# A change to a kernel

A Trainium2 kernel in raw Bass. Each change is traced through the code before it is run; then its result is given, and at the end why.

## The inputs

From the reference program:

~~~python
kernel_name = 'mk_conv_seq_d2_conv_nchw1024_r2_0e93b4'
~~~

The reference program's inputs, by name, type and shape:

~~~text
x: float32 [16, 512, 32, 32]
L0_conv_w1: float32 [32, 64, 144]
L0_conv_b1: float32 [2048]
L0_conv_w2: float32 [32, 16, 64]
L0_conv_b2: float32 [512]
L1_conv_theta_w: float32 [128, 512]
L1_conv_theta_b: float32 [128]
L1_conv_phi_w: float32 [128, 512]
L1_conv_phi_b: float32 [128]
L1_conv_g_w: float32 [128, 512]
L1_conv_g_b: float32 [128]
L1_conv_w_w: float32 [512, 128]
L1_conv_w_b: float32 [512]
L1_conv_bn_gamma: float32 [512]
L1_conv_bn_beta: float32 [512]
L1_conv_bn_mean: float32 [512]
L1_conv_bn_var: float32 [512]
~~~

## The kernel

This version passes the check below.

~~~python
import concourse.bass as bass
from concourse import mybir
from contextlib import ExitStack
F32 = mybir.dt.float32
F32R = mybir.dt.float32r
ALU = mybir.AluOpType
ACT = mybir.ActivationFunctionType
AX = mybir.AxisListType
P = 128
BATCH, CHANNELS, SIDE = 16, 512, 32
PIXELS = SIDE * SIDE
PITCH = SIDE + 2
PADDED = PITCH * PITCH
BLOCKS = CHANNELS // P
HALF = PIXELS // 2
HALF_ROWS = SIDE // 2
HIDDEN, MODEL_CH, WINDOW = 64, 16, 144
MODELS = 32
GROUPS = BLOCKS
PAIRS = 4
SLOTS = 2 * GROUPS
GROUP_CHUNKS = 9
SHIFTS = [(0, 0)] + [(r, c) for r in (-1, 0, 1) for c in (-1, 0, 1) if (r, c) != (0, 0)]
QBLOCKS = PIXELS // P
QUARTER = 2 * P
QUARTERS = PIXELS // QUARTER
ROWS_HELD = 4
ARRIVAL = (1, 3, 0, 2)
BY_VECTOR = 2
BN_EPS = 1e-5
def conv_attention(nc, x, w1_rows, w2_t, proj_t, ww, per_channel, out):
    with ExitStack() as ctx:
        def sb(name, shape, dt=F32):
            return ctx.enter_context(nc.sbuf_tensor(name, shape, dt))
        def sem(name):
            return ctx.enter_context(nc.semaphore(name))
        xp = sb("xp", [P, BLOCKS, PADDED])
        xp_hi = sb("xp_hi", [P, BLOCKS, PADDED], F32R)
        xp_lo = sb("xp_lo", [P, BLOCKS, PADDED], F32R)
        x1 = sb("x1", [P, BLOCKS, PIXELS])
        x1_hi = sb("x1_hi", [P, BLOCKS, PIXELS], F32R)
        x1_lo = sb("x1_lo", [P, BLOCKS, PIXELS], F32R)
        hidden = sb("hidden", [P, PAIRS, HALF])
        w_first = sb("w_first", [P, GROUPS, PAIRS, HIDDEN])
        w_last = sb("w_last", [P, GROUPS, PAIRS, HIDDEN])
        w_mid_hi = sb("w_mid_hi", [P, GROUPS, PAIRS, P], F32R)
        w_mid_lo = sb("w_mid_lo", [P, GROUPS, PAIRS, P], F32R)
        w2s = sb("w2s", [P, GROUPS * PAIRS, 2 * MODEL_CH])
        wp_hi = sb("wp_hi", [P, 3, BLOCKS, P], F32R)
        wp_lo = sb("wp_lo", [P, 3, BLOCKS, P], F32R)
        ww_hi = sb("ww_hi", [P, CHANNELS], F32R)
        ww_lo = sb("ww_lo", [P, CHANNELS], F32R)
        tp_hi = sb("tp_hi", [P, 2, PIXELS], F32R)
        tp_lo = sb("tp_lo", [P, 2, PIXELS], F32R)
        g_hi = sb("g_hi", [P, QBLOCKS, P], F32R)
        g_lo = sb("g_lo", [P, QBLOCKS, P], F32R)
        probs = sb("probs", [P, 2, PIXELS])
        pt_hi = sb("pt_hi", [P, QBLOCKS, QUARTER], F32R)
        pt_lo = sb("pt_lo", [P, QBLOCKS, QUARTER], F32R)
        y_hi = sb("y_hi", [P, QUARTER], F32R)
        y_lo = sb("y_lo", [P, QUARTER], F32R)
        ident = sb("ident", [P, P])
        columns = sb("columns", [P, per_channel.shape[1]])
        b1s, b2s, pbs = columns[:, 0:16], columns[:, 16:20], columns[:, 20:23]
        bn = columns[:, 23:43].rearrange("p (v k) -> p v k", v=5)
        inv = sb("inv", [P, BLOCKS])
        shift = sb("shift", [P, BLOCKS])
        bn_a = sb("bn_a", [P, BLOCKS])
        bn_b = sb("bn_b", [P, BLOCKS])
        neg_max = sb("neg_max", [P, 2])
        row_sum = sb("row_sum", [P, ROWS_HELD])
        row_inv = sb("row_inv", [P, ROWS_HELD])
        hidden_halves = hidden[:, :, :].rearrange("p q n -> p (q n)").rearrange("p (s n) -> p s n", s=2)
        softmax_rows = [probs[:, 0, :], probs[:, 1, :], hidden_halves[:, 0, :], hidden_halves[:, 1, :]]
        g_t = hidden_halves[:, 1, :]
        def stage(n, a):
            whole = isinstance(n, int) and n == 0
            return softmax_rows[a if whole else min(a, 2)]
        mid_raw = x1[:, 0:2, :].rearrange("p k n -> p (k n)").rearrange("p (g q m) -> p g q m", g=GROUPS, q=PAIRS)
        wp_raw = x1[:, 2:4, :].rearrange("p k n -> p (k n)")[:, 0:3 * BLOCKS * P].rearrange(
            "p (w k o) -> p w k o", w=3, k=BLOCKS)
        ww_raw = x1[:, 3, PIXELS - BLOCKS * P:PIXELS].rearrange("p (k o) -> p k o", k=BLOCKS)
        ps = ctx.enter_context(nc.psum_tensor("ps", [P, 8, HALF], F32))
        BANK_T, BANK_Y, BANK_DX = 4, 6, 7
        def y_bank(j):
            return BANK_Y + j % 2
        def z_bank(j, v):
            return y_bank(j + 1 - v)
        score_banks = [ps[:, 0:2, :], ps[:, 2:4, :]]
        def padded(t, k):
            return t[:, k, :].rearrange("p (h w) -> p h w", w=PITCH)
        padded_all = xp[:, :, :].rearrange("p k (h w) -> p k h w", w=PITCH)
        def shifted(t, chunk, half):
            dr, dc = SHIFTS[chunk // BLOCKS]
            r0 = 1 + dr + HALF_ROWS * half
            return padded(t, chunk % BLOCKS)[:, r0:r0 + HALF_ROWS, 1 + dc:1 + dc + SIDE]
        def inside(t, k):
            return padded(t, k)[:, 1:1 + SIDE, 1:1 + SIDE]
        w_mid_loaded = sem("w_mid_loaded")
        w_l0_loaded = sem("w_l0_loaded")
        w_l1_loaded = sem("w_l1_loaded")
        borders_zero = sem("borders_zero")
        w_mid_zero = sem("w_mid_zero")
        weights_zero = sem("weights_zero")
        ident_zero = sem("ident_zero")
        ident_ready = sem("ident_ready")
        w_mid_rounded = sem("w_mid_rounded")
        w_mid_split = sem("w_mid_split")
        wp_rounded = sem("wp_rounded")
        wp_split = sem("wp_split")
        bn_step = sem("bn_step")
        var_ready = sem("var_ready")
        std_ready = sem("std_ready")
        ww_scaled = sem("ww_scaled")
        ww_transposed = sem("ww_transposed")
        ww_rounded = sem("ww_rounded")
        ww_split = sem("ww_split")
        x_loaded = [sem(f"x_loaded_{a}") for a in range(BLOCKS)]
        xp_copied = sem("xp_copied")
        xp_rounded = sem("xp_rounded")
        xp_split_odd = sem("xp_split_odd")
        xp_split_even = sem("xp_split_even")
        hidden_summed = sem("hidden_summed")
        hidden_ready = sem("hidden_ready")
        dx_summed = sem("dx_summed")
        x1_ready = sem("x1_ready")
        x1_rounded = sem("x1_rounded")
        x1_split = sem("x1_split")
        projected = sem("projected")
        proj_biased = sem("proj_biased")
        tp_split = sem("tp_split")
        scored = sem("scored")
        max_found = sem("max_found")
        exp_done = sem("exp_done")
        inv_done = sem("inv_done")
        normalized = sem("normalized")
        transposed = sem("transposed")
        t_rounded = sem("t_rounded")
        t_split = sem("t_split")
        y_summed = sem("y_summed")
        y_rounded = sem("y_rounded")
        y_split = sem("y_split")
        z_summed = sem("z_summed")
        out_added = sem("out_added")
        stored = [sem("stored_0"), sem("stored_1")]
        TH, PH, G = 0, 1, 2
        PROJECTIONS = [(0, TH, 4), (0, PH, 5), (1, PH, 4), (0, G, 5), (1, G, 4), (1, TH, 6)]
        TP_ORDER = [p[:2] for p in PROJECTIONS if p[1] != G]
        def proj_step(half, w):
            return [p[:2] for p in PROJECTIONS].index((half, w))
        T_PER = 2 * (QBLOCKS + 1)
        block = ctx.enter_context(nc.Block())
        @block.sync
        def _(sp):
            def load_x(n, a):
                k = ARRIVAL[a]
                sp.dma_start(stage(n, a), x[n, k * P:(k + 1) * P, :]).then_inc(x_loaded[a], 16)
            def load_first_blocks(n):
                sp.wait_ge(transposed, (n - 1) * T_PER)
                load_x(n, 0)
                load_x(n, 1)
            def store_quarter(n, j):
                sp.wait_ge(out_added, n * 8 + 2 * j + 2)
                sp.dma_start(out[n, :, j * QUARTER:(j + 1) * QUARTER].rearrange("(k p) n -> p k n", p=P),
                             x1[:, :, j * QUARTER:(j + 1) * QUARTER]).then_inc(stored[j // 2], 16)
            def batch(n, has_next, has_second):
                if has_next:
                    sp.wait_ge(dx_summed, n * SLOTS + SLOTS)
                    load_x(n + 1, 2)
                    sp.wait_ge(xp_copied, (n + 1) * BLOCKS + 3)
                    load_x(n + 1, 3)
                for j in range(QUARTERS):
                    store_quarter(n, j)
                if has_second:
                    load_first_blocks(n + 2)
            load_x(0, 0)
            load_x(0, 1)
            rows = w1_rows.rearrange("(g r) d -> r g d", g=GROUPS)
            sp.wait_ge(w_mid_zero, 1)
            for q in range(PAIRS):
                at, cut = 2 * P * q, 32 * q + 16
                sp.dma_start(mid_raw[0:cut, :, q, 0:HIDDEN], rows[at + P:at + P + cut]).then_inc(w_mid_loaded, 16)
                sp.dma_start(mid_raw[cut:P, :, q, HIDDEN:P], rows[at + P + cut:at + 2 * P]).then_inc(w_mid_loaded, 16)
            load_x(0, 2)
            load_x(0, 3)
            sp.wait_ge(weights_zero, 1)
            for q in range(PAIRS):
                at = 2 * P * q
                sp.dma_start(w_first[32 * q:P, :, q, :], rows[at + 32 * q:at + P]).then_inc(w_l0_loaded, 16)
                sp.dma_start(w_last[0:32 * q + 32, :, q, :],
                             rows[at + 2 * P:at + 2 * P + 32 * q + 32]).then_inc(w_l0_loaded, 16)
            for half in range(2):
                sp.dma_start(w2s[half * HIDDEN:(half + 1) * HIDDEN, :, half * MODEL_CH:(half + 1) * MODEL_CH],
                             w2_t[half].rearrange("m d c -> d m c")).then_inc(w_l0_loaded, 16)
            sp.dma_start(columns[:, :], per_channel).then_inc(w_l0_loaded, 16)
            for w in range(3):
                sp.dma_start(wp_raw[:, w, :, :], proj_t[w].rearrange("(k p) o -> p k o", p=P)).then_inc(w_l1_loaded, 16)
            sp.dma_start(ww_raw, ww.rearrange("(k p) o -> p k o", p=P)).then_inc(w_l1_loaded, 16)
            sp.wait_ge(xp_copied, 2)
            load_x(1, 0)
            load_x(1, 1)
            with sp.Fori(0, BATCH - 2) as n:
                batch(n, True, True)
            batch(BATCH - 2, True, False)
            batch(BATCH - 1, False, False)
            for s in stored:
                sp.wait_ge(s, 16 * 2 * BATCH)
        W_MID_DMAS, W_L0_DMAS, W_L1_DMAS = 2 * PAIRS, 2 * PAIRS + 3, 4
        @block.tensor
        def _(pe):
            mm = nc.tensor.matmul
            def hidden_mid(n, s, q):
                half, grp = divmod(s, GROUPS)
                chunk = GROUP_CHUNKS * grp + 2 * q + 1
                if s > 0:
                    pe.wait_ge(hidden_ready, (n * SLOTS + s - 1) * PAIRS + q + 1)
                elif q < 2:
                    pe.wait_ge(xp_split_odd, n * BY_VECTOR + q + 1)
                if s == 1 and q == 0:
                    pe.wait_ge(xp_split_even, (n + 1) * (BLOCKS - BY_VECTOR))
                mid_hi, mid_lo = w_mid_hi[:, grp, q, :], w_mid_lo[:, grp, q, :]
                for i, (w, image) in enumerate(((mid_hi, xp_hi), (mid_hi, xp_lo), (mid_lo, xp_hi))):
                    mm(ps[:, q, :], w, shifted(image, chunk, half), start=(i == 0), stop=False, skip_group_check=True)
            def hidden_ends(n, s, q):
                half, grp = divmod(s, GROUPS)
                chunk = GROUP_CHUNKS * grp + 2 * q
                if s == 0 and q == 0:
                    pe.wait_ge(xp_copied, (n + 1) * BLOCKS)
                mm(ps[0:HIDDEN, q, :], w_first[:, grp, q, :], shifted(xp, chunk, half), start=False, stop=True,
                   skip_group_check=True)
                mm(ps[HIDDEN:P, q, :], w_last[:, grp, q, :], shifted(xp, chunk + 2, half), start=False, stop=True,
                   skip_group_check=True).then_inc(hidden_summed, 1)
            def dx(n, s):
                pe.wait_ge(hidden_ready, n * SLOTS * PAIRS + (s + 1) * PAIRS)
                if s > 0:
                    pe.wait_ge(x1_ready, n * SLOTS + s)
                elif not (isinstance(n, int) and n == 0):
                    pe.wait_ge(out_added, n * 8)
                for q in range(PAIRS):
                    last = mm(ps[32 * q:32 * q + 32, BANK_DX, :], w2s[:, (s % GROUPS) * PAIRS + q, :],
                              hidden[:, q, :], start=True, stop=True)
                last.then_inc(dx_summed, 1)
            def project(n, half, w):
                step = proj_step(half, w)
                bank = ps[:, PROJECTIONS[step][2], :]
                if step in (0, 2):
                    pe.wait_ge(x1_split, n * SLOTS + GROUPS * (half + 1))
                if 2 <= step < 5:
                    pe.wait_ge(tp_split, n * 4 + step - 1)
                cols = slice(half * HALF, (half + 1) * HALF)
                for k in range(BLOCKS):
                    mm(bank, wp_hi[:, w, k, :], x1_hi[:, k, cols], start=(k == 0), stop=False)
                    mm(bank, wp_hi[:, w, k, :], x1_lo[:, k, cols], start=False, stop=False)
                    last = mm(bank, wp_lo[:, w, k, :], x1_hi[:, k, cols], start=False, stop=(k == BLOCKS - 1))
                last.then_inc(projected, 1)
            def scores(n, i):
                if i == 0:
                    pe.wait_ge(tp_split, n * 4 + 3)
                if i == QBLOCKS // 2:
                    pe.wait_ge(tp_split, n * 4 + 4)
                if i >= 2:
                    pe.wait_ge(exp_done, n * QBLOCKS + i - 1)
                rows = slice(i * P, (i + 1) * P)
                for half in range(2):
                    bank, cols = ps[:, 2 * (i % 2) + half, :], slice(half * HALF, (half + 1) * HALF)
                    mm(bank, tp_hi[:, TH, rows], tp_hi[:, PH, cols], start=True, stop=False)
                    mm(bank, tp_hi[:, TH, rows], tp_lo[:, PH, cols], start=False, stop=False)
                    last = mm(bank, tp_lo[:, TH, rows], tp_hi[:, PH, cols], start=False, stop=True)
                last.then_inc(scored, 1)
            def transpose(n, tau):
                for u in range(2):
                    if tau == 0:
                        src = g_t
                        if u == 0:
                            pe.wait_ge(proj_biased, n * 6 + 5)
                    else:
                        if u == 0:
                            pe.wait_ge(normalized, n * QBLOCKS + tau)
                        pe.wait_ge(t_split, n * T_PER + 2 * (tau - 1) + u + 1)
                        src = softmax_rows[(tau - 1) % ROWS_HELD]
                    for v in range(4):
                        c = (4 * u + v) * P
                        last = nc.tensor.transpose(ps[:, BANK_T + u, v * P:(v + 1) * P], src[:, c:c + P], ident[:, :])
                    last.then_inc(transposed, 1)
            def attend(n, j):
                if j > 0:
                    pe.wait_ge(out_added, n * 8 + 2 * j - 1)
                bank = ps[:, y_bank(j), 0:QUARTER]
                for m in range(QBLOCKS):
                    if m % 4 == 0:
                        pe.wait_ge(t_split, n * T_PER + 2 * (2 * j + 2) + m // 4 + 1)
                    mm(bank, g_hi[:, m, :], pt_hi[:, m, :], start=(m == 0), stop=False)
                    mm(bank, g_hi[:, m, :], pt_lo[:, m, :], start=False, stop=False)
                    last = mm(bank, g_lo[:, m, :], pt_hi[:, m, :], start=False, stop=(m == QBLOCKS - 1))
                last.then_inc(y_summed, 1)
            def output(n, j, v):
                if v == 0:
                    pe.wait_ge(y_rounded, n * QUARTERS + j + 1)
                    if j > 0:
                        pe.wait_ge(out_added, n * 8 + 2 * j)
                places = [ps[:, z_bank(j, v), e * QUARTER:(e + 1) * QUARTER] for e in range(2)]
                for e in range(2):
                    c = slice((2 * v + e) * P, (2 * v + e + 1) * P)
                    mm(places[e], ww_hi[:, c], y_hi[:, :], start=(e == 0), stop=False, skip_group_check=True)
                    mm(places[e], ww_lo[:, c], y_hi[:, :], start=False, stop=False, skip_group_check=True)
                if v == 0:
                    pe.wait_ge(y_split, n * QUARTERS + j + 1)
                for e in range(2):
                    c = slice((2 * v + e) * P, (2 * v + e + 1) * P)
                    last = mm(places[e], ww_hi[:, c], y_lo[:, :], start=False, stop=True, skip_group_check=True)
                last.then_inc(z_summed, 1)
            def image_slot(n, s):
                for q in range(PAIRS):
                    hidden_mid(n, s, q)
                hidden_ends(n, s, 0)
                dx(n, s - 1)
                for q in range(1, PAIRS):
                    hidden_ends(n, s, q)
            def batch(n, has_next):
                project(n, 0, TH)
                dx(n, SLOTS - 1)
                project(n, 0, PH)
                project(n, 1, PH)
                project(n, 0, G)
                scores(n, 0)
                project(n, 1, G)
                scores(n, 1)
                transpose(n, 0)
                for i in range(QBLOCKS):
                    j = i // 2
                    if i % 2 == 0:
                        if i + 2 < QBLOCKS:
                            scores(n, i + 2)
                        elif has_next:
                            hidden_mid(n + 1, 0, 0)
                            hidden_mid(n + 1, 0, 1)
                        if j > 0:
                            attend(n, j - 1)
                        transpose(n, i + 1)
                        if i == 0:
                            project(n, 1, TH)
                    else:
                        if j > 0:
                            output(n, j - 1, 0)
                        if i + 2 < QBLOCKS:
                            scores(n, i + 2)
                        elif has_next:
                            hidden_mid(n + 1, 0, 2)
                            hidden_mid(n + 1, 0, 3)
                        transpose(n, i + 1)
                        if j > 0:
                            output(n, j - 1, 1)
                if has_next:
                    hidden_ends(n + 1, 0, 0)
                    hidden_ends(n + 1, 0, 1)
                attend(n, QUARTERS - 1)
                if has_next:
                    hidden_ends(n + 1, 0, 2)
                    hidden_ends(n + 1, 0, 3)
                output(n, QUARTERS - 1, 0)
                output(n, QUARTERS - 1, 1)
                if has_next:
                    for s in range(1, SLOTS):
                        image_slot(n + 1, s)
            pe.wait_ge(w_mid_split, 1)
            for q in range(PAIRS):
                hidden_mid(0, 0, q)
            pe.wait_ge(w_l0_loaded, 16 * W_L0_DMAS)
            for q in range(PAIRS):
                hidden_ends(0, 0, q)
            for s in range(1, GROUPS):
                pe.wait_ge(w_mid_split, s + 1)
                image_slot(0, s)
            pe.wait_ge(ident_ready, 1)
            pe.wait_ge(ww_scaled, BLOCKS)
            for k in range(BLOCKS):
                last = nc.tensor.transpose(ps[:, BANK_Y, k * P:(k + 1) * P], ww_raw[:, k, :], ident[:, :])
            last.then_inc(ww_transposed, 1)
            for s in range(GROUPS, SLOTS):
                image_slot(0, s)
            pe.wait_ge(wp_split, 1)
            pe.wait_ge(ww_split, 1)
            with pe.Fori(0, BATCH - 1) as n:
                batch(n, True)
            batch(BATCH - 1, False)
        @block.scalar
        def _(act):
            activation = nc.scalar.activation
            def relu(n, s, q):
                act.wait_ge(hidden_summed, n * SLOTS * PAIRS + s * PAIRS + q + 1)
                if q == 0 and s > 0:
                    act.wait_ge(dx_summed, n * SLOTS + s)
                grp = s % GROUPS
                activation(hidden[:, q, :], ps[:, q, :], ACT.Relu,
                           bias=b1s[:, grp * PAIRS + q:grp * PAIRS + q + 1]).then_inc(hidden_ready, 1)
            def round_x1(n, s):
                half, grp = divmod(s, GROUPS)
                act.wait_ge(x1_ready, n * SLOTS + s + 1)
                cols = slice(half * HALF, (half + 1) * HALF)
                nc.scalar.copy(x1_hi[:, grp, cols], x1[:, grp, cols]).then_inc(x1_rounded, 1)
            def bias_projection(n, half, w):
                step = proj_step(half, w)
                act.wait_ge(projected, n * 6 + step + 1)
                cols = slice(half * HALF, (half + 1) * HALF)
                if w == G:
                    act.wait_ge(dx_summed, n * SLOTS + SLOTS)
                dst = g_t[:, cols] if w == G else tp_hi[:, w, cols]
                activation(dst, ps[:, PROJECTIONS[step][2], :], ACT.Identity,
                           bias=pbs[:, w:w + 1]).then_inc(proj_biased, 1)
            def exp_rows(n, i):
                act.wait_ge(max_found, n * QBLOCKS + i + 1)
                if i < 3:
                    act.wait_ge(xp_copied, last_x_copied(n, i))
                else:
                    act.wait_ge(transposed, n * T_PER + 2 * (i - ROWS_HELD) + 4)
                e = slice(i % ROWS_HELD, i % ROWS_HELD + 1)
                activation(softmax_rows[i % ROWS_HELD], score_banks[i % 2], ACT.Exp,
                           bias=neg_max[:, i % 2:i % 2 + 1], accum_out=row_sum[:, e]).then_inc(exp_done, 1)
            def last_x_copied(n, i):
                if isinstance(n, int) and n == BATCH - 1:
                    return BATCH * BLOCKS
                return (n + 1) * BLOCKS + (i + 1 if i < 2 else BLOCKS)
            def round_transposed(n, tau):
                for u in range(2):
                    act.wait_ge(transposed, n * T_PER + 2 * tau + u + 1)
                    src = ps[:, BANK_T + u, :].rearrange("p (m n) -> p m n", m=4)
                    if tau == 0:
                        dst = g_hi[:, 4 * u:4 * u + 4, :]
                    else:
                        if u == 0 and tau >= 3 and tau % 2 == 1:
                            act.wait_ge(y_summed, n * QUARTERS + (tau - 1) // 2)
                        c = (tau - 1) % 2 * P
                        dst = pt_hi[:, 4 * u:4 * u + 4, c:c + P]
                    nc.scalar.copy(dst, src).then_inc(t_rounded, 1)
            def round_y(n, j):
                act.wait_ge(y_summed, n * QUARTERS + j + 1)
                if j > 0:
                    act.wait_ge(z_summed, n * 8 + 2 * j)
                nc.scalar.copy(y_hi[:, :], ps[:, y_bank(j), 0:QUARTER]).then_inc(y_rounded, 1)
            def round_image(n, a):
                act.wait_ge(xp_copied, n * BLOCKS + a + 1)
                nc.scalar.copy(xp_hi[:, ARRIVAL[a], :], xp[:, ARRIVAL[a], :]).then_inc(xp_rounded, 1)
            def image_slot(n, s):
                relu(n, s, 0)
                round_x1(n, s - 1)
                for q in range(1, PAIRS):
                    relu(n, s, q)
            def batch(n, has_next):
                bias_projection(n, 0, TH)
                round_x1(n, SLOTS - 1)
                bias_projection(n, 0, PH)
                if has_next:
                    round_image(n + 1, 0)
                bias_projection(n, 1, PH)
                if has_next:
                    round_image(n + 1, 1)
                bias_projection(n, 0, G)
                if has_next:
                    round_image(n + 1, 2)
                bias_projection(n, 1, G)
                exp_rows(n, 0)
                round_transposed(n, 0)
                exp_rows(n, 1)
                exp_rows(n, 2)
                for i in range(QBLOCKS):
                    j = i // 2
                    if i % 2 == 0 and j > 0:
                        if i + 2 < QBLOCKS:
                            exp_rows(n, i + 2)
                        round_y(n, j - 1)
                        round_transposed(n, i + 1)
                    else:
                        round_transposed(n, i + 1)
                        if i == 0:
                            bias_projection(n, 1, TH)
                        if 2 < i + 2 < QBLOCKS:
                            exp_rows(n, i + 2)
                    if i == 6 and has_next:
                        round_image(n + 1, 3)
                if has_next:
                    relu(n + 1, 0, 0)
                    relu(n + 1, 0, 1)
                round_y(n, QUARTERS - 1)
                if has_next:
                    relu(n + 1, 0, 2)
                    relu(n + 1, 0, 3)
                    for s in range(1, SLOTS):
                        image_slot(n + 1, s)
            round_image(0, 0)
            act.wait_ge(w_mid_loaded, 16 * W_MID_DMAS)
            for grp in range(GROUPS):
                nc.scalar.copy(w_mid_hi[:, grp, :, :], mid_raw[:, grp, :, :]).then_inc(w_mid_rounded, 1)
                if grp < BLOCKS - 1:
                    round_image(0, grp + 1)
            act.wait_ge(w_l0_loaded, 16 * W_L0_DMAS)
            for q in range(PAIRS):
                relu(0, 0, q)
            act.wait_ge(w_l1_loaded, 16 * W_L1_DMAS)
            nc.scalar.copy(wp_hi[:, :, :, :], wp_raw).then_inc(wp_rounded, 1)
            act.wait_ge(var_ready, 1)
            nc.scalar.sqrt(bn_b[:, :], bn_a[:, :]).then_inc(std_ready, 1)
            nc.scalar.preload_act_table(ACT.Exp)
            for s in range(1, GROUPS):
                image_slot(0, s)
            act.wait_ge(ww_transposed, 1)
            nc.scalar.copy(ww_hi[:, :], ps[:, BANK_Y, :]).then_inc(ww_rounded, 1)
            for s in range(GROUPS, SLOTS):
                image_slot(0, s)
            with act.Fori(0, BATCH - 1) as n:
                batch(n, True)
            batch(BATCH - 1, False)
        @block.vector
        def _(dve):
            stt = nc.vector.scalar_tensor_tensor
            def sum_x1(n, s):
                half, grp = divmod(s, GROUPS)
                dve.wait_ge(dx_summed, n * SLOTS + s + 1)
                image = inside(xp, grp)[:, half * HALF_ROWS:(half + 1) * HALF_ROWS, :]
                stt(out=x1[:, grp, half * HALF:(half + 1) * HALF].rearrange("p (h w) -> p h w", w=SIDE),
                    in0=ps[:, BANK_DX, :].rearrange("p (h w) -> p h w", w=SIDE), scalar=b2s[:, grp:grp + 1],
                    in1=image, op0=ALU.add, op1=ALU.add).then_inc(x1_ready, 1)
            def split_x1(n, s):
                half, grp = divmod(s, GROUPS)
                cols = slice(half * HALF, (half + 1) * HALF)
                dve.wait_ge(x1_rounded, n * SLOTS + s + 1)
                nc.vector.tensor_tensor(x1_lo[:, grp, cols], x1[:, grp, cols], x1_hi[:, grp, cols].bitcast(F32),
                                        ALU.subtract).then_inc(x1_split, 1)
            def split_projection(n, half, w):
                step = proj_step(half, w)
                dve.wait_ge(proj_biased, n * 6 + step + 1)
                cols = slice(half * HALF, (half + 1) * HALF)
                stt(out=tp_lo[:, w, cols], in0=ps[:, PROJECTIONS[step][2], :], scalar=pbs[:, w:w + 1],
                    in1=tp_hi[:, w, cols].bitcast(F32), op0=ALU.add, op1=ALU.subtract).then_inc(tp_split, 1)
            def copy_image(n, a):
                dve.wait_ge(x_loaded[a], (n + 1) * 16)
                nc.vector.tensor_copy(inside(xp, ARRIVAL[a]), stage(n, a).rearrange("p (h w) -> p h w", w=SIDE)
                                      ).then_inc(xp_copied, 1)
            def split_image(n, a):
                k = ARRIVAL[a]
                dve.wait_ge(xp_rounded, n * BLOCKS + a + 1)
                nc.vector.tensor_tensor(xp_lo[:, k, :], xp[:, k, :], xp_hi[:, k, :].bitcast(F32),
                                        ALU.subtract).then_inc(xp_split_odd, 1)
            def find_max(n, i):
                dve.wait_ge(scored, n * QBLOCKS + i + 1)
                nc.vector.tensor_reduce(neg_max[:, i % 2:i % 2 + 1], score_banks[i % 2], op=ALU.max, axis=AX.XY,
                                        negate=True).then_inc(max_found, 1)
            def invert_sum(n, i):
                e = slice(i % ROWS_HELD, i % ROWS_HELD + 1)
                dve.wait_ge(exp_done, n * QBLOCKS + i + 1)
                nc.vector.reciprocal(row_inv[:, e], row_sum[:, e]).then_inc(inv_done, 1)
            def split_transposed(n, tau):
                for u in range(2):
                    dve.wait_ge(t_rounded, n * T_PER + 2 * tau + u + 1)
                    src = ps[:, BANK_T + u, :].rearrange("p (m n) -> p m n", m=4)
                    if tau == 0:
                        hi, lo = (t[:, 4 * u:4 * u + 4, :] for t in (g_hi, g_lo))
                    else:
                        c = (tau - 1) % 2 * P
                        hi, lo = (t[:, 4 * u:4 * u + 4, c:c + P] for t in (pt_hi, pt_lo))
                    nc.vector.tensor_tensor(lo, src, hi.bitcast(F32), ALU.subtract).then_inc(t_split, 1)
            def split_y(n, j):
                dve.wait_ge(y_rounded, n * QUARTERS + j + 1)
                nc.vector.tensor_tensor(y_lo[:, :], ps[:, y_bank(j), 0:QUARTER], y_hi[:, :].bitcast(F32),
                                        ALU.subtract).then_inc(y_split, 1)
            def add_out(n, j, v):
                dve.wait_ge(z_summed, n * 8 + 2 * j + v + 1)
                for e in range(2):
                    k = 2 * v + e
                    place = x1[:, k, j * QUARTER:(j + 1) * QUARTER]
                    last = stt(out=place, in0=ps[:, z_bank(j, v), e * QUARTER:(e + 1) * QUARTER],
                               scalar=shift[:, k:k + 1], in1=place, op0=ALU.add, op1=ALU.add)
                last.then_inc(out_added, 1)
            def batch(n, has_next):
                split_projection(n, 0, TH)
                sum_x1(n, SLOTS - 1)
                split_x1(n, SLOTS - 1)
                if has_next:
                    dve.wait_ge(hidden_summed, (n + 1) * SLOTS * PAIRS)
                    copy_image(n + 1, 0)
                split_projection(n, 0, PH)
                if has_next:
                    copy_image(n + 1, 1)
                    split_image(n + 1, 0)
                    copy_image(n + 1, 2)
                split_projection(n, 1, PH)
                if has_next:
                    split_image(n + 1, 1)
                    copy_image(n + 1, 3)
                find_max(n, 0)
                invert_sum(n, 0)
                find_max(n, 1)
                split_transposed(n, 0)
                find_max(n, 2)
                invert_sum(n, 1)
                split_transposed(n, 1)
                split_projection(n, 1, TH)
                for i in range(1, QBLOCKS):
                    j = i // 2
                    if i + 1 < QBLOCKS:
                        invert_sum(n, i + 1)
                    if i % 2 == 1 and j > 0:
                        add_out(n, j - 1, 0)
                    if i + 2 < QBLOCKS:
                        find_max(n, i + 2)
                    if i % 2 == 0 and j > 0:
                        split_y(n, j - 1)
                    split_transposed(n, i + 1)
                    if i % 2 == 1 and j > 0:
                        add_out(n, j - 1, 1)
                split_y(n, QUARTERS - 1)
                add_out(n, QUARTERS - 1, 0)
                add_out(n, QUARTERS - 1, 1)
                if has_next:
                    dve.wait_ge(stored[0], (n + 1) * 32)
                    for s in range(GROUPS):
                        sum_x1(n + 1, s)
                        split_x1(n + 1, s)
                    dve.wait_ge(stored[1], (n + 1) * 32)
                    for s in range(GROUPS, SLOTS - 1):
                        sum_x1(n + 1, s)
                        split_x1(n + 1, s)
            nc.vector.memset(mid_raw, 0.0).then_inc(w_mid_zero, 1)
            dve.wait_ge(borders_zero, 1)
            copy_image(0, 0)
            copy_image(0, 1)
            split_image(0, 0)
            def split_w_mid(grp):
                dve.wait_ge(w_mid_rounded, grp + 1)
                nc.vector.tensor_tensor(w_mid_lo[:, grp, :, :], mid_raw[:, grp, :, :],
                                        w_mid_hi[:, grp, :, :].bitcast(F32), ALU.subtract).then_inc(w_mid_split, 1)
            split_w_mid(0)
            split_image(0, 1)
            copy_image(0, 2)
            copy_image(0, 3)
            for grp in range(1, GROUPS):
                split_w_mid(grp)
            dve.wait_ge(wp_rounded, 1)
            nc.vector.tensor_tensor(wp_lo[:, :, :, :], wp_raw, wp_hi[:, :, :, :].bitcast(F32),
                                    ALU.subtract).then_inc(wp_split, 1)
            steps = [0]
            def chain(instruction):
                steps[0] += 1
                instruction.then_inc(bn_step, 1)
                dve.wait_ge(bn_step, steps[0])
            WB, GAMMA, BETA, MEAN, VAR = range(5)
            tt, ts = nc.vector.tensor_tensor, nc.vector.tensor_scalar
            dve.wait_ge(w_l0_loaded, 16 * W_L0_DMAS)
            dve.wait_ge(w_l1_loaded, 16 * W_L1_DMAS)
            ts(bn_a[:, :], bn[:, VAR, :], BN_EPS, None, ALU.add).then_inc(var_ready, 1)
            dve.wait_ge(std_ready, 1)
            chain(nc.vector.reciprocal(inv[:, :], bn_b[:, :]))
            chain(tt(bn_b[:, :], inv[:, :], inv[:, :], ALU.mult))
            chain(tt(bn_b[:, :], bn_b[:, :], bn_a[:, :], ALU.mult))
            chain(ts(bn_b[:, :], bn_b[:, :], -0.5, 1.5, ALU.mult, ALU.add))
            chain(tt(inv[:, :], inv[:, :], bn_b[:, :], ALU.mult))
            chain(tt(inv[:, :], inv[:, :], bn[:, GAMMA, :], ALU.mult))
            chain(tt(shift[:, :], bn[:, WB, :], bn[:, MEAN, :], ALU.subtract))
            chain(tt(shift[:, :], shift[:, :], inv[:, :], ALU.mult))
            chain(tt(shift[:, :], shift[:, :], bn[:, BETA, :], ALU.add))
            for k in range(BLOCKS):
                ts(ww_raw[:, k, :], ww_raw[:, k, :], inv[:, k:k + 1], None, ALU.mult).then_inc(ww_scaled, 1)
            for s in range(GROUPS - 1):
                sum_x1(0, s)
                split_x1(0, s)
            dve.wait_ge(ww_rounded, 1)
            tt(ww_lo[:, :], ps[:, BANK_Y, :], ww_hi[:, :].bitcast(F32), ALU.subtract).then_inc(ww_split, 1)
            for s in range(GROUPS - 1, SLOTS - 1):
                sum_x1(0, s)
                split_x1(0, s)
            with dve.Fori(0, BATCH - 1) as n:
                batch(n, True)
            batch(BATCH - 1, False)
        @block.gpsimd
        def _(pool):
            def normalize(n, i):
                pool.wait_ge(inv_done, n * QBLOCKS + i + 1)
                rows, e = softmax_rows[i % ROWS_HELD], slice(i % ROWS_HELD, i % ROWS_HELD + 1)
                nc.gpsimd.tensor_tensor(rows, rows, row_inv[:, e].to_broadcast([P, PIXELS]),
                                        ALU.mult).then_inc(normalized, 1)
            def split_image(n, a):
                k = ARRIVAL[a]
                pool.wait_ge(xp_rounded, n * BLOCKS + a + 1)
                nc.gpsimd.tensor_tensor(xp_lo[:, k, :], xp[:, k, :], xp_hi[:, k, :].bitcast(F32),
                                        ALU.subtract).then_inc(xp_split_even, 1)
            def batch(n, has_next):
                if has_next:
                    split_image(n + 1, 2)
                normalize(n, 0)
                for i in range(1, QBLOCKS):
                    normalize(n, i)
                if has_next:
                    split_image(n + 1, 3)
            for edge in (padded_all[:, :, 0:PITCH:PITCH - 1, :], padded_all[:, :, 1:1 + SIDE, 0:PITCH:PITCH - 1]):
                last = nc.gpsimd.memset(edge, 0.0)
            last.then_inc(borders_zero, 1)
            nc.gpsimd.memset(w_first[:, :, :, :], 0.0)
            nc.gpsimd.memset(w_last[:, :, :, :], 0.0)
            nc.gpsimd.memset(w2s[:, :, :], 0.0).then_inc(weights_zero, 1)
            nc.gpsimd.memset(ident[:, :], 0.0).then_inc(ident_zero, 1)
            pool.wait_ge(ident_zero, 1)
            nc.gpsimd.affine_select(out=ident[:, :], in_=ident[:, :], compare_op=ALU.not_equal, fill=1.0, base=0,
                                    pattern=[[-1, P]], channel_multiplier=1).then_inc(ident_ready, 1)
            split_image(0, 2)
            split_image(0, 3)
            with pool.Fori(0, BATCH - 1) as n:
                batch(n, True)
            batch(BATCH - 1, False)
def kernel(x, L0_conv_w1, L0_conv_b1, L0_conv_w2, L0_conv_b2, L1_conv_theta_w, L1_conv_theta_b, L1_conv_phi_w,
           L1_conv_phi_b, L1_conv_g_w, L1_conv_g_b, L1_conv_w_w, L1_conv_w_b, L1_conv_bn_gamma, L1_conv_bn_beta,
           L1_conv_bn_mean, L1_conv_bn_var):
    import numpy as np
    import concourse.bacc as bacc
    from concourse.bass_utils import run_bass_kernel_spmd
    x = np.asarray(x)
    arrays = {
        "x": x.reshape(BATCH, CHANNELS, PIXELS),
        "w1_rows": np.asarray(L0_conv_w1).transpose(0, 2, 1).reshape(MODELS * WINDOW, HIDDEN),
        "w2_t": np.asarray(L0_conv_w2).transpose(0, 2, 1).reshape(MODELS // 2, 2, HIDDEN, MODEL_CH).transpose(1, 0, 2, 3),
        "proj_t": np.stack([np.asarray(w).T for w in (L1_conv_theta_w, L1_conv_phi_w, L1_conv_g_w)]),
        "ww": np.asarray(L1_conv_w_w),
        "per_channel": np.concatenate([np.asarray(v).reshape(-1, P) for v in (
            L0_conv_b1, L0_conv_b2, L1_conv_theta_b, L1_conv_phi_b, L1_conv_g_b, L1_conv_w_b, L1_conv_bn_gamma,
            L1_conv_bn_beta, L1_conv_bn_mean, L1_conv_bn_var)]).T,
    }
    arrays = {name: np.ascontiguousarray(a) for name, a in arrays.items()}
    nc = bacc.Bacc("TRN2", target_bir_lowering=False, num_devices=1)
    aps = {name: nc.dram_tensor(f"in_{name}", a.shape, mybir.dt.from_np(a.dtype), kind="ExternalInput").ap()
           for name, a in arrays.items()}
    out = nc.dram_tensor("out", (BATCH, CHANNELS, PIXELS), F32, kind="ExternalOutput").ap()
    conv_attention(nc, out=out, **aps)
    r = run_bass_kernel_spmd(nc, [{f"in_{name}": a for name, a in arrays.items()}], core_ids=[0])
    return r.results[0]["out"].reshape(x.shape)
~~~

## The check

Each version is built for the chip and then run in the instruction-level simulator with its race detector on. The run must end, and the outputs must be finite and agree with the reference within bounds. A version can fail by a data race, a semaphore race, a deadlock, NaN or inf, wrong values, a read of memory that it has not written, or a refusal by the build. The simulator fills memory that was never written with NaN and refuses most reads of bytes that still belong to an earlier tile. The race detector takes semaphore waits and drains, with what follows from them, as order. Queue order serves between TensorE's matmuls and transposes, except in the row-tile case below; on another engine it does not order a compute instruction's write after an earlier compute instruction's read, whatever the distance. It also counts as data races, when nothing orders them, two engines on one PSUM bank and 32-partition quadrant, reads included; two matmuls from different row tiles of one tiling mode into one bank and quadrant; and two Pool instructions in which different Q7 cores both read or both write the same 16 partitions, the cores being counted from each operand's start partition. A wait on an engine's compute instruction covers its earlier compute instructions. Most reads of SBUF or PSUM bytes last written under another tensor's name are refused, padding included.

## Change 1, to the kernel above

~~~diff
--- before.py
+++ after.py
@@ -27,7 +27,11 @@
 ROWS_HELD = 4
 ARRIVAL = (1, 3, 0, 2)
 BY_VECTOR = 2
+BAND = 32
+STACK_ROWS = 3 * BAND
 BN_EPS = 1e-5
+def pair_order(s):
+    return (0, 1, 2, 3) if s == 0 else (0, 3, 1, 2)
 def conv_attention(nc, x, w1_rows, w2_t, proj_t, ww, per_channel, out):
     with ExitStack() as ctx:
         def sb(name, shape, dt=F32):
@@ -50,13 +54,9 @@
         wp_lo = sb("wp_lo", [P, 3, BLOCKS, P], F32R)
         ww_hi = sb("ww_hi", [P, CHANNELS], F32R)
         ww_lo = sb("ww_lo", [P, CHANNELS], F32R)
-        tp_hi = sb("tp_hi", [P, 2, PIXELS], F32R)
-        tp_lo = sb("tp_lo", [P, 2, PIXELS], F32R)
-        g_hi = sb("g_hi", [P, QBLOCKS, P], F32R)
-        g_lo = sb("g_lo", [P, QBLOCKS, P], F32R)
+        w_stack = sb("w_stack", [STACK_ROWS, GROUPS, 3, HIDDEN], F32R)
+        arena = sb("arena", [P, 10 * PIXELS], F32R)
         probs = sb("probs", [P, 2, PIXELS])
-        pt_hi = sb("pt_hi", [P, QBLOCKS, QUARTER], F32R)
-        pt_lo = sb("pt_lo", [P, QBLOCKS, QUARTER], F32R)
         y_hi = sb("y_hi", [P, QUARTER], F32R)
         y_lo = sb("y_lo", [P, QUARTER], F32R)
         ident = sb("ident", [P, P])
@@ -70,6 +70,24 @@
         neg_max = sb("neg_max", [P, 2])
         row_sum = sb("row_sum", [P, ROWS_HELD])
         row_inv = sb("row_inv", [P, ROWS_HELD])
+        held = sb("held", [P, 1])
+        def in_arena(at, blocks, cols):
+            return arena[:, at * PIXELS:at * PIXELS + blocks * cols].rearrange("p (b c) -> p b c", b=blocks)
+        tp_hi, tp_lo = in_arena(0, 2, PIXELS), in_arena(2, 2, PIXELS)
+        pt_hi, pt_lo = in_arena(4, QBLOCKS, QUARTER), in_arena(6, QBLOCKS, QUARTER)
+        g_hi, g_lo = in_arena(8, QBLOCKS, P), in_arena(9, QBLOCKS, P)
+        BANDS = (slice(0, BAND), slice(P - BAND, P))
+        LOW, HIGH = 0, 1
+        def stack_index(grp, band):
+            return 2 * ((grp - 1) % GROUPS) + band
+        def stack_of(grp, band):
+            at = stack_index(grp, band) * PADDED
+            return arena[0:STACK_ROWS, at:at + PADDED]
+        def stack_block(grp):
+            return (GROUP_CHUNKS * grp + 2) % BLOCKS
+        STACKS_IN_TP = 3
+        assert STACKS_IN_TP * PADDED <= 4 * PIXELS
+        assert 2 * GROUPS * PADDED <= 10 * PIXELS
         hidden_halves = hidden[:, :, :].rearrange("p q n -> p (q n)").rearrange("p (s n) -> p s n", s=2)
         softmax_rows = [probs[:, 0, :], probs[:, 1, :], hidden_halves[:, 0, :], hidden_halves[:, 1, :]]
         g_t = hidden_halves[:, 1, :]
@@ -77,6 +95,8 @@
             whole = isinstance(n, int) and n == 0
             return softmax_rows[a if whole else min(a, 2)]
         mid_raw = x1[:, 0:2, :].rearrange("p k n -> p (k n)").rearrange("p (g q m) -> p g q m", g=GROUPS, q=PAIRS)
+        w_stack_raw = x1[0:STACK_ROWS, 0, 0:3 * GROUPS * HIDDEN].rearrange(
+            "p (g v d) -> p g v d", g=GROUPS, v=3)
         wp_raw = x1[:, 2:4, :].rearrange("p k n -> p (k n)")[:, 0:3 * BLOCKS * P].rearrange(
             "p (w k o) -> p w k o", w=3, k=BLOCKS)
         ww_raw = x1[:, 3, PIXELS - BLOCKS * P:PIXELS].rearrange("p (k o) -> p k o", k=BLOCKS)
@@ -90,14 +110,17 @@
         def padded(t, k):
             return t[:, k, :].rearrange("p (h w) -> p h w", w=PITCH)
         padded_all = xp[:, :, :].rearrange("p k (h w) -> p k h w", w=PITCH)
-        def shifted(t, chunk, half):
+        def shifted_in(image, chunk, half):
             dr, dc = SHIFTS[chunk // BLOCKS]
             r0 = 1 + dr + HALF_ROWS * half
-            return padded(t, chunk % BLOCKS)[:, r0:r0 + HALF_ROWS, 1 + dc:1 + dc + SIDE]
+            return image.rearrange("p (h w) -> p h w", w=PITCH)[:, r0:r0 + HALF_ROWS, 1 + dc:1 + dc + SIDE]
+        def shifted(t, chunk, half):
+            return shifted_in(t[:, chunk % BLOCKS, :], chunk, half)
         def inside(t, k):
             return padded(t, k)[:, 1:1 + SIDE, 1:1 + SIDE]
         w_mid_loaded = sem("w_mid_loaded")
         w_l0_loaded = sem("w_l0_loaded")
+        w_stack_loaded = sem("w_stack_loaded")
         w_l1_loaded = sem("w_l1_loaded")
         borders_zero = sem("borders_zero")
         w_mid_zero = sem("w_mid_zero")
@@ -106,6 +129,9 @@
         ident_ready = sem("ident_ready")
         w_mid_rounded = sem("w_mid_rounded")
         w_mid_split = sem("w_mid_split")
+        w_stack_zero = sem("w_stack_zero")
+        w_stack_rounded = sem("w_stack_rounded")
+        w_stack_split = sem("w_stack_split")
         wp_rounded = sem("wp_rounded")
         wp_split = sem("wp_split")
         bn_step = sem("bn_step")
@@ -120,6 +146,7 @@
         xp_rounded = sem("xp_rounded")
         xp_split_odd = sem("xp_split_odd")
         xp_split_even = sem("xp_split_even")
+        stacked = [sem(f"stacked_{g}") for g in range(GROUPS)]
         hidden_summed = sem("hidden_summed")
         hidden_ready = sem("hidden_ready")
         dx_summed = sem("dx_summed")
@@ -196,6 +223,11 @@
             for w in range(3):
                 sp.dma_start(wp_raw[:, w, :, :], proj_t[w].rearrange("(k p) o -> p k o", p=P)).then_inc(w_l1_loaded, 16)
             sp.dma_start(ww_raw, ww.rearrange("(k p) o -> p k o", p=P)).then_inc(w_l1_loaded, 16)
+            sp.wait_ge(w_stack_zero, 1)
+            for part in range(3):
+                place = w_stack_raw[part * BAND:(part + 1) * BAND]
+                sp.dma_start(place[:, :, 2, :], rows[2 * P:2 * P + BAND]).then_inc(w_stack_loaded, 16)
+                sp.dma_start(place[:, :, 0, :], rows[7 * P - BAND:7 * P]).then_inc(w_stack_loaded, 16)
             sp.wait_ge(xp_copied, 2)
             load_x(1, 0)
             load_x(1, 1)
@@ -213,10 +245,10 @@
                 half, grp = divmod(s, GROUPS)
                 chunk = GROUP_CHUNKS * grp + 2 * q + 1
                 if s > 0:
-                    pe.wait_ge(hidden_ready, (n * SLOTS + s - 1) * PAIRS + q + 1)
+                    pe.wait_ge(hidden_ready, (n * SLOTS + s - 1) * PAIRS + pair_order(s - 1).index(q) + 1)
                 elif q < 2:
                     pe.wait_ge(xp_split_odd, n * BY_VECTOR + q + 1)
-                if s == 1 and q == 0:
+                if s == 1 and q == pair_order(0)[0]:
                     pe.wait_ge(xp_split_even, (n + 1) * (BLOCKS - BY_VECTOR))
                 mid_hi, mid_lo = w_mid_hi[:, grp, q, :], w_mid_lo[:, grp, q, :]
                 for i, (w, image) in enumerate(((mid_hi, xp_hi), (mid_hi, xp_lo), (mid_lo, xp_hi))):
@@ -230,6 +262,21 @@
                    skip_group_check=True)
                 mm(ps[HIDDEN:P, q, :], w_last[:, grp, q, :], shifted(xp, chunk + 2, half), start=False, stop=True,
                    skip_group_check=True).then_inc(hidden_summed, 1)
+            def hidden_stacked(n, s):
+                half, grp = divmod(s, GROUPS)
+                if s <= GROUPS:
+                    pe.wait_ge(stacked[grp], (n + 1) * 6 * 16)
+                w = w_stack[:, grp, :, :].rearrange("p v d -> p (v d)")
+                for q, band, chunk, w_cols in ((0, LOW, 2, w[:, HIDDEN:3 * HIDDEN]), (3, HIGH, 6, w[:, 0:2 * HIDDEN])):
+                    mm(ps[:, q, :], w_cols, shifted_in(stack_of(grp, band), GROUP_CHUNKS * grp + chunk, half),
+                       start=False, stop=False, skip_group_check=True)
+            def hidden_outer(n, s):
+                half, grp = divmod(s, GROUPS)
+                chunk = GROUP_CHUNKS * grp
+                mm(ps[0:HIDDEN, 0, :], w_first[:, grp, 0, :], shifted(xp, chunk, half), start=False, stop=True,
+                   skip_group_check=True).then_inc(hidden_summed, 1)
+                mm(ps[HIDDEN:P, 3, :], w_last[:, grp, 3, :], shifted(xp, chunk + GROUP_CHUNKS - 1, half),
+                   start=False, stop=True, skip_group_check=True).then_inc(hidden_summed, 1)
             def dx(n, s):
                 pe.wait_ge(hidden_ready, n * SLOTS * PAIRS + (s + 1) * PAIRS)
                 if s > 0:
@@ -310,12 +357,13 @@
                     last = mm(places[e], ww_hi[:, c], y_lo[:, :], start=False, stop=True, skip_group_check=True)
                 last.then_inc(z_summed, 1)
             def image_slot(n, s):
-                for q in range(PAIRS):
+                for q in pair_order(s - 1):
                     hidden_mid(n, s, q)
-                hidden_ends(n, s, 0)
+                hidden_stacked(n, s)
+                hidden_outer(n, s)
                 dx(n, s - 1)
-                for q in range(1, PAIRS):
-                    hidden_ends(n, s, q)
+                hidden_ends(n, s, 1)
+                hidden_ends(n, s, 2)
             def batch(n, has_next):
                 project(n, 0, TH)
                 dx(n, SLOTS - 1)
@@ -368,6 +416,7 @@
             pe.wait_ge(w_l0_loaded, 16 * W_L0_DMAS)
             for q in range(PAIRS):
                 hidden_ends(0, 0, q)
+            pe.wait_ge(w_stack_split, 1)
             for s in range(1, GROUPS):
                 pe.wait_ge(w_mid_split, s + 1)
                 image_slot(0, s)
@@ -387,7 +436,7 @@
         def _(act):
             activation = nc.scalar.activation
             def relu(n, s, q):
-                act.wait_ge(hidden_summed, n * SLOTS * PAIRS + s * PAIRS + q + 1)
+                act.wait_ge(hidden_summed, (n * SLOTS + s) * PAIRS + pair_order(s).index(q) + 1)
                 if q == 0 and s > 0:
                     act.wait_ge(dx_summed, n * SLOTS + s)
                 grp = s % GROUPS
@@ -441,10 +490,12 @@
                 act.wait_ge(xp_copied, n * BLOCKS + a + 1)
                 nc.scalar.copy(xp_hi[:, ARRIVAL[a], :], xp[:, ARRIVAL[a], :]).then_inc(xp_rounded, 1)
             def image_slot(n, s):
-                relu(n, s, 0)
+                order = pair_order(s)
+                relu(n, s, order[0])
+                relu(n, s, order[1])
                 round_x1(n, s - 1)
-                for q in range(1, PAIRS):
-                    relu(n, s, q)
+                relu(n, s, order[2])
+                relu(n, s, order[3])
             def batch(n, has_next):
                 bias_projection(n, 0, TH)
                 round_x1(n, SLOTS - 1)
@@ -495,6 +546,8 @@
             act.wait_ge(w_l0_loaded, 16 * W_L0_DMAS)
             for q in range(PAIRS):
                 relu(0, 0, q)
+            act.wait_ge(w_stack_loaded, 6 * 16)
+            nc.scalar.copy(w_stack[:, :, :, :], w_stack_raw).then_inc(w_stack_rounded, 1)
             act.wait_ge(w_l1_loaded, 16 * W_L1_DMAS)
             nc.scalar.copy(wp_hi[:, :, :, :], wp_raw).then_inc(wp_rounded, 1)
             act.wait_ge(var_ready, 1)
@@ -632,8 +685,15 @@
             split_image(0, 1)
             copy_image(0, 2)
             copy_image(0, 3)
-            for grp in range(1, GROUPS):
+            split_w_mid(1)
+            dve.wait_ge(w_mid_split, 2)
+            nc.vector.memset(w_stack_raw, 0.0).then_inc(w_stack_zero, 1)
+            for grp in range(2, GROUPS):
                 split_w_mid(grp)
+            dve.wait_ge(w_stack_rounded, 1)
+            middle = slice(BAND, 2 * BAND)
+            nc.vector.tensor_tensor(w_stack[middle], w_stack_raw[middle], w_stack[middle].bitcast(F32),
+                                    ALU.subtract).then_inc(w_stack_split, 1)
             dve.wait_ge(wp_rounded, 1)
             nc.vector.tensor_tensor(wp_lo[:, :, :, :], wp_raw, wp_hi[:, :, :, :].bitcast(F32),
                                     ALU.subtract).then_inc(wp_split, 1)
@@ -682,6 +742,23 @@
                 pool.wait_ge(xp_rounded, n * BLOCKS + a + 1)
                 nc.gpsimd.tensor_tensor(xp_lo[:, k, :], xp[:, k, :], xp_hi[:, k, :].bitcast(F32),
                                         ALU.subtract).then_inc(xp_split_even, 1)
+            def hold():
+                nc.gpsimd.tensor_tensor(held[:, :], ident[:, 0:1], ident[:, 0:1], ALU.mult)
+            def stack(n, first, last):
+                for grp in (1, 2, 3, 0):
+                    for band in (LOW, HIGH):
+                        if not first <= stack_index(grp, band) < last:
+                            continue
+                        k = stack_block(grp)
+                        a = ARRIVAL.index(k)
+                        if a < BY_VECTOR:
+                            pool.wait_ge(xp_split_odd, n * BY_VECTOR + a + 1)
+                        else:
+                            pool.wait_ge(xp_split_even, n * (BLOCKS - BY_VECTOR) + a - BY_VECTOR + 1)
+                        hold()
+                        for part, image in enumerate((xp_hi, xp_hi, xp_lo)):
+                            pool.dma_start(stack_of(grp, band)[part * BAND:(part + 1) * BAND, :],
+                                           image[BANDS[band], k, :]).then_inc(stacked[grp], 16)
             def batch(n, has_next):
                 if has_next:
                     split_image(n + 1, 2)
@@ -689,7 +766,13 @@
                 for i in range(1, QBLOCKS):
                     normalize(n, i)
                 if has_next:
+                    pool.wait_ge(scored, (n + 1) * QBLOCKS)
+                    hold()
+                    stack(n + 1, 0, STACKS_IN_TP)
                     split_image(n + 1, 3)
+                    pool.wait_ge(y_summed, (n + 1) * QUARTERS)
+                    hold()
+                    stack(n + 1, STACKS_IN_TP, 2 * GROUPS)
             for edge in (padded_all[:, :, 0:PITCH:PITCH - 1, :], padded_all[:, :, 1:1 + SIDE, 0:PITCH:PITCH - 1]):
                 last = nc.gpsimd.memset(edge, 0.0)
             last.then_inc(borders_zero, 1)
@@ -702,6 +785,7 @@
                                     pattern=[[-1, P]], channel_multiplier=1).then_inc(ident_ready, 1)
             split_image(0, 2)
             split_image(0, 3)
+            stack(0, 0, 2 * GROUPS)
             with pool.Fori(0, BATCH - 1) as n:
                 batch(n, True)
             batch(BATCH - 1, False)
~~~

### Trace

1. Hunks in order.
- Constants BAND=32, STACK_ROWS=96 and `pair_order` are added.
- tp, g and pt become views of one F32R `arena`. `w_stack` and `held` are added, with stack views over the arena.
- `w_stack_raw` is laid over x1 block 0. `shifted_in` is factored out.
- New semaphores: w_stack_loaded/zero/rounded/split and stacked[0..3].
- Sync loads six pieces into `w_stack_raw`.
- PE: `hidden_mid` waits by pair order. `hidden_stacked` and `hidden_outer` replace the ends of q=0 and q=3 for s≥1 (banks 0, 3). PE gains a wait on w_stack_split.
- ACT: relu order changes and a `w_stack` copy is added.
- DVE: a memset of `w_stack_raw` and the middle-band subtraction are added.
- Pool: `hold`, `stack`, and waits on scored and y_summed are added.

2. Space, in bytes per partition.
- Three xp tensors 55488, three x1 49152, hidden 8192, w_first and w_last 8192, w_mid 16384, w2s 2048.
- wp 12288, ww 4096, w_stack 3072, arena 40960, probs 8192, y 2048, ident 512, columns 172, small ones 108.
- The sum is 210904. The usable space is about 212,800, so about 1,900 remain. Rounding about ten small tensors up to 32 bytes costs a few hundred at most. It fits.

3. Do the stacked weights pair with the right image rows?
- Row 256 of a group starts chunk 2, and `rows[2 * P:2 * P + BAND]` goes to v=2. For q=0 this is what `w_last[0:32]` held, for output columns 64..127.
- `w[:, HIDDEN:3*HIDDEN]` is [v1=0, v2], so columns 0..63 add zero and 64..127 get the last piece.
- For q=3, at=768. `w_first[96:128]` held rows 864..895, which is `rows[7*P-BAND:7*P]`, in v=0. `w[:, 0:128]` is [v0, 0]. Correct.
- Chunk 9g+6 has the same block as 9g+2 (mod 4). Its shift comes from `shifted_in`, and its partitions 96..127 are band HIGH. Correct.
- `hidden_outer` keeps chunk 9g for q=0 and 9g+8 for q=3. The old q=3 last used chunk 2·3+2=8. It agrees.

4. Does the three-part precision split work?
- Image parts are (xp_hi, xp_hi, xp_lo). Weight parts are hi, raw−hi (middle = 32..63), hi. The products are hi·hi + lo·hi + hi·lo, as in `hidden_mid`.
- v=1 is zero from the memset, and zero minus zero stays zero.
- Both DVE inputs start at partition 32, one quadrant, so the cross-quadrant hang does not apply.

5. Do the bytes under `w_stack_raw` collide?
- It covers x1[0:96,0,0:768], the mid_raw of groups 0 and 1.
- DVE runs `split_w_mid(1)`, then `dve.wait_ge(w_mid_split, 2)`, so its own reads are done. The ACT reads are covered by w_mid_rounded≥2.
- Sync waits for w_stack_zero, ACT for w_stack_loaded 96 = 6·16, DVE for w_stack_rounded.
- The next writer is `sum_x1(0,0)` on x1[:,0,0:512], a write after DVE's own read. It waits dx_summed≥1. dx(0,0) is in image_slot(0,1), after `pe.wait_ge(w_stack_split, 1)`. That orders it.

6. Can start-up block?
- ACT reaches w_stack_loaded after relu(0,0,0..3). Those need hidden_ends(0,0), which PE issues before w_stack_split.
- Sync needs w_stack_zero, which DVE reaches after w_mid_rounded 2. ACT gives that before any relu. The chain has no cycle.

7. Stack order and counts.
- stack_block: grp 1→3, 2→0, 3→1, 0→2. With ARRIVAL (1,3,0,2), a = 1, 2, 0, 3.
- Waits for image n: xp_split_odd 2n+2, xp_split_even 2n+1, xp_split_odd 2n+1, xp_split_even 2n+2.
- In `batch`, stack(n+1,0,3) takes indices 0,1 (grp 1) and 2 (grp 2 LOW). Of Pool's own splits this needs only split_image(n+1,2), already issued. Block 2 comes after split_image(n+1,3), so no self-wait hangs.
- Each group receives 2 bands × 3 parts × 16 = 96. PE waits (n+1)·96 at s=1,2,3,4 (groups 1,2,3,0). Slots 5..7 reuse groups 1..3. Only full totals are awaited, and the next image's increments start after scored (n+1)·8, past the earlier waits. No mixed count meets a wait.

8. Does a DMA overwrite live arena data?
- Indices 0..2 end at element 3468 < 4096, inside tp. The last tp reads are scores(n,7), and Pool waits scored (n+1)·8. DVE and ACT accesses to tp precede it through tp_split.
- Index 3 spans 3468..4624 and reaches pt. The last index ends at 9248, into g_lo. Pool waits y_summed (n+1)·4, after attend(n,3), the last reader of pt and g. t_split covers the DVE reads.
- In reverse: is tp rewritten under a stacked read? `bias_projection(n+1,0,TH)` waits projected, issued on PE after slot 7. pt and g writes wait on transposed, later still. All is ordered.

9. Is xp_hi or xp_lo rewritten while a DMA reads it? The next `copy_image` waits hidden_summed (n+1)·32, which follows PE's four stacked waits. round_image and both splits hang from xp_copied. hidden_summed gets 2 from outer and 2 from ends per slot, still 4.

10. Pair order.
- PE increments for q 0,3,1,2. relu waits index+1 in that order and ACT runs the same order. `hidden_mid` for s uses pair_order(s−1): for s=1, 0,1,2,3; for s=5, waits base+1 (q=0), +2 (q=3), +3, +4.
- relu(s,3) writes hidden[:,3], read by dx(s−1). relu(s,0) just before waited dx_summed n·8+s. ACT then reads bank 3 while PE works on banks 1 and 2. Ends of slot s touch neither bank 0 nor 3. No collision.
- relu(s,0) needs dx(s−1), which needs the relus of s−1 and x1_ready from sum_x1(s−2). ACT's round_x1(s−1) needs sum_x1(s−1), fed by dx(s−1). No cycle.

11. Operand rules.
- The DMA is F32R to F32R, which counts as casting, and casting belongs to Pool's queue. It is issued there.
- Destination dim 0 steps partitions and rows are contiguous. K=96 starts at row 0 and needs more than 64 rows, so it is no separate small row tile beside the K=128 matmuls.
- In slots s≥1, columns 64..127 of bank 0 get no stop=True from the hidden matmuls. last_mm has no effect on the data, and these calls carry skip_group_check.

12. `hold` reads ident and writes held.
- ident was written by affine_select on the same cores, with two split_image instructions between, and is never rewritten. held is never read, so only write after write in one queue, same partitions to same cores. The stated check rejects write after read on a queue. This is neither, though the Trainium skill does not say how such repeats are judged.

13. Forecast: no failing place was found. The riskiest access is the stack DMA over pt and g, closed by `pool.wait_ge(y_summed, (n + 1) * QUARTERS)`. Remaining doubt lies in `hold` and the unstopped half bank. The version should pass.

Verdict before the run: it passes the check (chance of passing: 83 in 100).

### Result

The version failed with a data race.

~~~text
RaceCondition: Single-core race (core 0)
READ(ident) without proper synchronization with prior op WRITE(ident) which is Pool instruction #12, but this READ is only synchronized with Pool instructions through #10.
Prior Instruction I-2734 :  PL TensorScalarAffineSelect out=[dt.float32@ident_set:[[128, 128], [1, 128]]] in=[R[Pool_val_1065353216_2735], dt.float32@ident_set:[[128, 128], [1, 128]]] base=0 pattern=[[-1, 128]] channel_multiplier=1 compare_op=AluOpType.not_equal fill_value=nan  update:S[ident_ready]++1
Current Instruction I-2742 :  PL TensorTensor wait:S[xp_split_odd]>=2 out=[dt.float32@held_set:[[1, 128], [1, 1]]] in=[dt.float32@ident_set:[[128, 128], [1, 1]], dt.float32@ident_set:[[128, 128], [1, 1]]] op=AluOpType.mult 
~~~

## Trying a fix

The message names a read of `ident` by `hold` (I-2742) after the write by `affine_select` (I-2734). The read is synchronized with Pool only through #10, while the writer is #12. That `hold`, waiting for `xp_split_odd` 2, is the first in `stack(0, 0, 2 * GROUPS)`. The engine waited for `ident_zero`, but never for `ident_ready`; the two splits between supply no wait on it. The change's `hold` added this read, and step 12 took queue order for enough. A repair needs a Pool wait for `ident_ready` before the first `hold`; once there, it covers every later one. The same slip stands in the output: successive calls rewrite `held[:, :]` with no wait covering the previous write. Ten columns, one per call of a batch, remove those overlaps.

~~~diff
--- before.py
+++ after.py
@@ -71,5 +71,5 @@
         row_sum = sb("row_sum", [P, ROWS_HELD])
         row_inv = sb("row_inv", [P, ROWS_HELD])
-        held = sb("held", [P, 1])
+        held = sb("held", [P, 2 * GROUPS + 2])
         def in_arena(at, blocks, cols):
             return arena[:, at * PIXELS:at * PIXELS + blocks * cols].rearrange("p (b c) -> p b c", b=blocks)
@@ -743,6 +743,6 @@
                 nc.gpsimd.tensor_tensor(xp_lo[:, k, :], xp[:, k, :], xp_hi[:, k, :].bitcast(F32),
                                         ALU.subtract).then_inc(xp_split_even, 1)
-            def hold():
-                nc.gpsimd.tensor_tensor(held[:, :], ident[:, 0:1], ident[:, 0:1], ALU.mult)
+            def hold(at):
+                nc.gpsimd.tensor_tensor(held[:, at:at + 1], ident[:, 0:1], ident[:, 0:1], ALU.mult)
             def stack(n, first, last):
                 for grp in (1, 2, 3, 0):
@@ -756,5 +756,5 @@
                         else:
                             pool.wait_ge(xp_split_even, n * (BLOCKS - BY_VECTOR) + a - BY_VECTOR + 1)
-                        hold()
+                        hold(stack_index(grp, band))
                         for part, image in enumerate((xp_hi, xp_hi, xp_lo)):
                             pool.dma_start(stack_of(grp, band)[part * BAND:(part + 1) * BAND, :],
@@ -768,9 +768,9 @@
                 if has_next:
                     pool.wait_ge(scored, (n + 1) * QBLOCKS)
-                    hold()
+                    hold(2 * GROUPS)
                     stack(n + 1, 0, STACKS_IN_TP)
                     split_image(n + 1, 3)
                     pool.wait_ge(y_summed, (n + 1) * QUARTERS)
-                    hold()
+                    hold(2 * GROUPS + 1)
                     stack(n + 1, STACKS_IN_TP, 2 * GROUPS)
             for edge in (padded_all[:, :, 0:PITCH:PITCH - 1, :], padded_all[:, :, 1:1 + SIDE, 0:PITCH:PITCH - 1]):
@@ -784,4 +784,5 @@
             nc.gpsimd.affine_select(out=ident[:, :], in_=ident[:, :], compare_op=ALU.not_equal, fill=1.0, base=0,
                                     pattern=[[-1, P]], channel_multiplier=1).then_inc(ident_ready, 1)
+            pool.wait_ge(ident_ready, 1)
             split_image(0, 2)
             split_image(0, 3)
~~~

The wait covers the `ident` write before any `hold`, and its increment is already issued, so it cannot deadlock. Startup uses columns 0 to 7 and a batch each of ten once. Reuse follows the `scored` wait, which depends through `transposed` on `normalized` and so covers earlier Pool writes. `held` grows by 36 bytes within the roughly 1,900 left. A stack DMA race hidden by this stop is the main remaining risk, so passing is likely rather than certain. Chance of passing: 77 in 100.

The patched version passed the check.

The run confirms that the patch removes the reported race. It only quiets the check, because nothing uses the product of that read and the outputs are the same with or without the wait. The patched version was not run on a chip. "A repair needs a Pool wait for `ident_ready`" is too strict: any wait or drain before the first `hold` that covers `affine_select` would do. The columns of `held` were not tested alone, so their need is unproven. "successive calls rewrite `held[:, :]` with no wait covering the previous write" is too broad: the `scored` wait covers the last `hold` of the batch before. Waiting before the two splits is earlier than needed. No part of the change is given up.

## Why change 1 failed

The deciding rule, from the check and the message, is that Pool program order does not order a read after a write; a semaphore wait or a drain must. A wait on another engine helps only if its order leads back to the writer, and DVE's start-up work had none that reached it.

On a chip the code settles it: the product goes only to `held`, which nothing reads, and PE waits on `ident_ready` before its own use of `ident`. A stale read would harm no output, so only the checker objects. In the passing kernel no Pool instruction read `ident` after `affine_select`.

The trace in hindsight. Step 12 took same cores and distance as order. It then weighed only the repeated writes of `held`, and never asked which wait covered the read of `ident`.

The printed code showed the gap. The same queue has `pool.wait_ge(ident_zero, 1)` between the memset and `affine_select`, yet nothing similar before `hold()`. The check takes waits and drains as order and grants queue order to TensorE. Step 7 had already listed group 1 first with a = 1, hence an `xp_split_odd` wait, which DVE raises. A wait on `xp_split_even` would have covered the earlier Pool instructions, but that comes only with group 2.

Step 13 ranked the stack DMA over pt and g as riskiest and missed the plain operand of the new instruction. Its doubt about the half bank without a stop was not borne out by the patched version, which keeps those matmuls.

To carry over. When a dummy Pool instruction is added to carry a wait, check its own operands: each tensor that it reads needs a wait or a drain that covers the writer, on the writer's own semaphore or on something ordered after it, even if that writer is earlier in the same Pool queue and the result is thrown away.
